# A change to a kernel

A Trainium2 kernel in raw Bass. Each change is traced through the code before it is run; then its result is given, and at the end why.

## The inputs

The reference program's inputs, by name, type and shape:

~~~text
L0_attn_x: float32 [2, 2048, 128]
L0_attn_w_q: float32 [128, 1024]
L0_attn_w_k: float32 [128, 1024]
L0_attn_w_v: float32 [128, 2048]
L0_attn_w_a: float32 [128, 16]
L0_attn_w_b: float32 [128, 16]
L0_attn_w_g: float32 [128, 2048]
L0_attn_w_out: float32 [2048, 128]
L0_attn_A_log: float32 [16]
L0_attn_dt_bias: float32 [16]
L0_attn_conv_q: float32 [1024, 4]
L0_attn_conv_k: float32 [1024, 4]
L0_attn_conv_v: float32 [2048, 4]
L0_attn_norm_w: float32 [128]
L0_ffn_wqkv: float32 [2, 128, 1536]
L0_ffn_q_scale: float32 [2, 64]
L0_ffn_k_scale: float32 [2, 64]
L0_ffn_wo: float32 [2, 512, 128]
L0_ffn_ln_g: float32 [2, 128]
L0_ffn_ln_b: float32 [2, 128]
L0_ffn_w1: float32 [2, 128, 682]
L0_ffn_b1: float32 [2, 682]
L0_ffn_w2: float32 [2, 341, 128]
L0_ffn_b2: float32 [2, 128]
L1_attn_time_maa_x: float32 [128]
L1_attn_time_maa: float32 [4, 1, 1, 128]
L1_attn_maa_w1: float32 [128, 128]
L1_attn_maa_w2: float32 [4, 32, 128]
L1_attn_decay_w1: float32 [64, 128]
L1_attn_decay_w2: float32 [64, 128]
L1_attn_aaa_w1: float32 [16, 128]
L1_attn_aaa_w2: float32 [16, 128]
L1_attn_kkk_w1: float32 [16, 128]
L1_attn_kkk_w2: float32 [16, 128]
L1_attn_gate_w1: float32 [128, 128]
L1_attn_gate_w2: float32 [128, 128]
L1_attn_ma_w1: float32 [16, 128]
L1_attn_ma_w2: float32 [16, 128]
L1_attn_mk_w1: float32 [16, 128]
L1_attn_mk_w2: float32 [16, 128]
L1_attn_time_decay: float32 [128]
L1_attn_time_faaaa: float32 [128]
L1_attn_time_aaaaa: float32 [128]
L1_attn_time_misc_a: float32 [128]
L1_attn_time_misc_k: float32 [128]
L1_attn_Wr: float32 [128, 128]
L1_attn_Wk: float32 [128, 128]
L1_attn_Wv: float32 [128, 128]
L1_attn_Wo: float32 [128, 128]
L1_attn_ln_w: float32 [128]
L1_attn_ln_b: float32 [128]
L1_ffn_wqkv: float32 [2, 128, 1536]
L1_ffn_q_scale: float32 [2, 64]
L1_ffn_k_scale: float32 [2, 64]
L1_ffn_wo: float32 [2, 512, 128]
L1_ffn_ln_g: float32 [2, 128]
L1_ffn_ln_b: float32 [2, 128]
L1_ffn_w1: float32 [2, 128, 682]
L1_ffn_b1: float32 [2, 682]
L1_ffn_w2: float32 [2, 341, 128]
L1_ffn_b2: float32 [2, 128]
~~~

## The kernel

This version passes the check below. Parts that the changes do not touch are left out, as marked.

~~~python
from contextlib import ExitStack, contextmanager
import numpy as np
import concourse.bass as bass
from concourse import mybir
F32 = mybir.dt.float32
ALU = mybir.AluOpType
ACT = mybir.ActivationFunctionType
AX_X = mybir.AxisListType.X
P = 128
B, T, D = 2, 2048, 128
NC = T // P
HALF = P // 2
# ... lines 13 to 38 left out
class Signal:
    def __init__(self, sem, per, primed=False):
        self.sem, self.per, self.primed = sem, per, primed
# ... lines 42 to 44 left out
    def now(self, turn, k=None):
        k = self.per - 1 if k is None else k
        return self.sem, turn * self.per + (self.per * self.primed + k + 1)
    def before(self, turn, k=None):
        assert self.primed
        k = self.per - 1 if k is None else k
        return self.sem, turn * self.per + (k + 1)
# ... lines 52 to 67 left out
        self.eng, self.sem, self.per, self.k, self.turn = eng, sem, per, 0, 0
# ... lines 69 to 76 left out
H, DK, DV, TAPS, G = 16, 64, 128, 4, 4
HG = H // G
QKV = 2 * H * DK + H * DV
PAD = TAPS - 1
# ... lines 81 to 110 left out
def gated_delta(nc, A, cst, xT, x1T, sems):
    names = ["w_q", "w_k", "w_v", "w_a", "w_b", "w_g", "w_out", "A_log", "dt_bias", "conv_q", "conv_k", "conv_v", "norm_w"]
    W = {n: A["L0_attn_" + n] for n in names}
    with ExitStack() as ctx:
        def sb(name, shape):
            return ctx.enter_context(nc.sbuf_tensor("gd_" + name, shape, F32))
# ... lines 117 to 123 left out
        S = sb("S", [P, H // 2, DV])
# ... lines 125 to 174 left out
        kT = sb("kT", [P, H // 2, P])
# ... lines 176 to 193 left out
        Tm, o, R = gV, decay, v
# ... lines 195 to 209 left out
        proj_mm, proj_out = sig("proj_mm", 12), sig("proj_out", 12)
# ... lines 211 to 213 left out
        kd_s = sig("k_decayed", G)
        gate_s = sig("gate_scaled", 1)
        kk_mm, nA_s = sig("kk_mm", G), sig("nA", G)
        kq_mm, PT_s = sig("kq_mm", G), sig("PT", G)
# ... lines 218 to 223 left out
        ks_mm, R_s = sig("ks_mm", G), sig("R", G)
        d_mm, dl_s = sig("d_mm", G), sig("delta", G)
        qs_mm, o1_s = sig("qs_mm", G), sig("o_state", G)
        pd_mm, o_s = sig("pd_mm", G), sig("o", G)
        s_mm, Sd_s, S_s = sig("s_mm", G), sig("S_decayed", G), sig("S", G, primed=True)
# ... lines 229 to 236 left out
        def bank(gi):
            return ps[gi][:].rearrange("p (h x) -> p h x", h=HG)
        def half(gi):
            return slice(64 * (gi % 2), 64 * (gi % 2) + 64)
        def pair(h):
            return (h // 8) * 4 + h % 4
        def even(t, h0, h1, s):
            return t[:, h0:h1].rearrange("p h (n two s) -> p h n two s", two=2, s=s)[:, :, :, 0, :]
        def diagonal(t, q):
            return t[BASE * q:BASE * (q + 1), :, BASE * q:BASE * (q + 1)]
        def of_group(gi, part):
            first = H * part + 8 * (gi // 2)
            return qk[:, first:first + 8].rearrange("p (k two) x -> p two k x", two=2)[:, gi % 2]
        def k_dec(gi):
            return of_group(gi, 0)
        with nc.Block() as block:
            @block.sync
            def _(sp):
                def turn(n):
                    sp.wait_ge(*nA_s.now(n))
                    for q in range(NB):
                        sp.dma_start(blocks_dram[q].rearrange("h k m -> k h m"), diagonal(nA, q)).then_inc(blk_out.sem, 16)
                    sp.wait_ge(*blk_out.now(n))
                    sp.dma_start(sysL.rearrange("p k m -> p (k m)"), blocks_dram.rearrange("q h k m -> (q h) (k m)")).then_inc(blk_in.sem, 16)
                    sp.wait_ge(*inv_s.now(n))
                    sp.dma_start(inverse_dram.rearrange("q h i j -> (q h) (i j)"), sysT.rearrange("p i j -> p (i j)")).then_inc(inv_out.sem, 16)
                    sp.wait_ge(*Tm_zero.now(n))
                    sp.wait_ge(*inv_out.now(n))
                    for q in range(NB):
                        sp.dma_start(diagonal(Tm, q), inverse_dram[q].rearrange("h i j -> i h j")).then_inc(T_in.sem, 16)
                with sp.Fori(0, B * NC) as n:
                    turn(n)
                sp.wait_ge(*T_in.now(B * NC - 1))
            @block.tensor
            def _(pe):
                w = lambda pair_: pe.wait_ge(*pair_)
                ident = cst[:, C_IDENT:C_IDENT + P]
                def project(n, i):
                    if 2 <= i < 4 or i >= 6:
                        w(proj_out.now(n, i - 2))
                    elif i >= 4:
                        w(t_out.now(n, i - 2))
                    for t in range(TAPS if i < 8 else 1):
                        ins = pe.matmul(ps[4 + i % 2][:], xwin[:, t:t + P] if i < 8 else xwin[:, PAD:PAD + P],
                                        taps[:, t, 512 * SLICE[i]:512 * (SLICE[i] + 1)] if i < 8 else w_g[:, 512 * (i - 8):512 * (i - 7)],
                                        start=(t == 0), stop=(t == TAPS - 1 or i >= 8))
                    ins.then_inc(proj_mm.sem, 1)
                def early(n):
                    w(win.now(n))
                    pe.matmul(ps[6][:, 0:2 * H], xwin[:, PAD:PAD + P], w_ab[:], start=True, stop=True).then_inc(ab_mm.sem, 1)
                    for i in range(4):
                        project(n, i)
                def turn_qk(n, part):
                    w((kn_s if part else qn_s).now(n))
                    for q in range(2):
                        m = 2 * (1 - part) + q
                        w(proj_out.now(n, 2 + q) if m < 2 else t_out.now(n, q))
                        for k in range(4):
                            first = H * part + 8 * q + 2 * k
                            ins = pe.transpose(ps[4 + q][:, P * k:P * (k + 1)], qk[:, first:first + 2].rearrange("p h x -> p (h x)"), ident)
                        ins.then_inc(t_mm.sem, 1)
                def k_products(n, part):
                    for g0 in range(0, G, 2):
                        w(t_out.now(n, 2 * (1 - part) + g0 // 2))
                        w(exp_s.now(n, g0 + 1) if part else nA_s.now(n, g0 + 1))
                        for k in range(HG):
                            for gi in (g0, g0 + 1):
                                at = pair(HG * gi + k)
                                ins = pe.matmul(bank(gi)[:, k], kT[half(gi), at], (kT if part else qT)[half(gi), at], start=True, stop=True)
                                if k == HG - 1:
                                    ins.then_inc((kk_mm if part else kq_mm).sem, 1)
                def decay_sums(n):
                    w(g_s.now(n))
                    pe.matmul(ps[6][:, 0:H], cst[:, C_UPTO:C_UPTO + P], g[:], start=True, stop=True)
                    pe.matmul(ps[6][:, H:2 * H], cst[:, C_ONES:C_ONES + P], g[:], start=True, stop=True).then_inc(c_mm.sem, 1)
                    for gi in range(G):
                        w(gV_s.now(n, gi)); w(yT_s.before(n, gi))
                        pe.matmul(ps[gi][:], cst[:, C_LATER:C_LATER + P], heads(gV, gi), start=True, stop=True).then_inc(log_mm.sem, 1)
                def turn_T(n, gi, level):
                    for k in range(HG):
                        ins = pe.transpose(ps[4 + gi][:, P * k:P * (k + 1)], Tm[:, HG * gi + k], ident)
                    ins.then_inc(x_mm.sem, 1)
                def late(n, b):
                    for i in range(5, 12):
# ... lines 321 to 336 stand in the diff
                            for gi in (g0, g0 + 1):
                                at = pair(HG * gi + k)
# ... lines 339 to 344 stand in the diff
                        turn_T(n, gi, 0)
                    for l, s in enumerate(LEVELS):
                        for gi in range(G):
                            w(Tl_s.now(n, G * (l - 1) + gi) if l else R_s.now(n, gi))
                            for k in range(HG):
                                h = HG * gi + k
                                if s == HALF:
                                    ins = pe.matmul(ps[gi][HALF:P, 64 * k:64 * (k + 1)], nA[:, h, HALF:P], Tm[:, h, 0:HALF], start=True, stop=True)
                                else:
                                    ins = pe.matmul(ps[gi][:, 64 * k:64 * (k + 1)], nA[:, h], even(Tm, h, h + 1, s)[:, 0], start=True, stop=True)
                            ins.then_inc(z_mm.sem, 1)
                        for gi in range(G):
                            w(z_s.now(n, G * l + gi)); w(x_s.now(n, G * l + gi))
                            for k in range(HG):
                                h = HG * gi + k
                                if s == HALF:
                                    ins = pe.matmul(ps[gi][0:HALF, 64 * k:64 * (k + 1)], Z[:, h], X[:, h, HALF:P], start=True, stop=True)
                                else:
                                    ins = pe.matmul(ps[gi][:, 64 * k:64 * (k + 1)], X[:, h], Z[:, h], start=True, stop=True)
                            ins.then_inc(tz_mm.sem, 1)
                        if s < HALF:
                            for gi in range(G):
                                w(Tl_s.now(n, G * l + gi))
                                turn_T(n, gi, l + 1)
                    for gi in range(G):
                        w(Tl_s.now(n, G * (NL - 1) + gi))
                        for k in range(HG):
                            h = HG * gi + k
                            ins = pe.matmul(bank(gi)[:, k], X[:, h], R[:, h], start=True, stop=True)
                        ins.then_inc(d_mm.sem, 1)
                    for gi in range(G):
                        w(dl_s.now(n, gi))
                        for k in range(HG):
                            h = HG * gi + k
                            ins = pe.matmul(bank(gi)[:, k], PT[:, h], delta[:, h], start=True, stop=True)
                        ins.then_inc(pd_mm.sem, 1)
                    for g0 in range(0, G, 2):
                        w(o_s.now(n, g0 + 1)); w(kd_s.now(n, g0 + 1))
                        for k in range(HG):
                            for gi in (g0, g0 + 1):
                                ins = pe.matmul(bank(gi)[half(gi), k], k_dec(gi)[:, k], delta[:, HG * gi + k], start=True, stop=True)
                                if k == HG - 1:
                                    ins.then_inc(s_mm.sem, 1)
                def turn_y(n):
                    for gi in range(G):
                        w(y_s.now(n, gi)); w(S_s.now(n, gi))
                        for k in range(HG):
                            ins = pe.transpose(bank(gi)[:, k], y[:, HG * gi + k], ident)
                        ins.then_inc(yt_mm.sem, 1)
                def output(n, groups):
                    for gi in groups:
                        w(yT_s.now(n, gi))
                        for k in range(HG):
                            h = HG * gi + k
                            ins = pe.matmul(ps[7][:, 0:P], w_out[:, h], yT[:, h], start=(h == 0), stop=(h == H - 1))
                    if G - 1 in groups:
                        ins.then_inc(out_mm.sem, 1)
                def mid(n):
                    turn_qk(n, 1)
                    decay_sums(n)
                    k_products(n, 1)
                    turn_qk(n, 0)
                    project(n, 4)
                    k_products(n, 0)
                def tail_and_mid(n):
                    turn_y(n)
                    output(n, range(0, G // 2))
                    turn_qk(n + 1, 1)
                    decay_sums(n + 1)
                    output(n, range(G // 2, G))
                    k_products(n + 1, 1)
                    turn_qk(n + 1, 0)
                    project(n + 1, 4)
                    k_products(n + 1, 0)
                with pe.Fori(0, B) as b:
                    early(b * NC)
                    mid(b * NC)
                    with pe.Fori(0, NC - 1) as c:
                        n = b * NC + c
                        late(n, b)
                        early(n + 1)
                        tail_and_mid(n)
                    late(b * NC + (NC - 1), b)
                    turn_y(b * NC + (NC - 1))
                    output(b * NC + (NC - 1), range(G))
            @block.scalar
            def _(act):
                yT_s.prime(act)
                w = lambda pair_: act.wait_ge(*pair_)
                def project(n, i):
                    w(proj_mm.now(n, i))
                    src = ps[4 + i % 2][:]
                    if i < 4:
                        dst = qk[:, 8 * SLICE[i]:8 * (SLICE[i] + 1)].rearrange("p (k two) x -> p two k x", two=2)
                        src = src.rearrange("p (two k x) -> p two k x", two=2, k=4)
                    else:
                        dst = (v[:, 4 * (i - 4):4 * (i - 3)] if i < 8 else gate[:, 4 * (i - 8):4 * (i - 7)]).rearrange("p h x -> p (h x)")
                    act.activation(dst, src, ACT.Silu).then_inc(proj_out.sem, 1)
                def early(n):
                    w(abs_s.now(n))
                    act.activation(e_ab[:], e_ab[:], ACT.Exp, scale=-1.0).then_inc(e_ab_s.sem, 1)
                    for i in range(4):
                        project(n, i)
                def copy_qk(n, part):
                    for q in range(2):
                        w(t_mm.now(n, 2 * (1 - part) + q))
                        dst = (kT if part else qT)[:, 4 * q:4 * q + 4]
                        act.activation(dst.rearrange("p h x -> p (h x)"), ps[4 + q][:], ACT.Copy).then_inc(t_out.sem, 1)
                def mid(n):
                    copy_qk(n, 1)
                    w(c_mm.now(n)); w(S_s.before(n))
                    act.activation(e_c[:], ps[6][:, 0:2 * H], ACT.Exp).then_inc(c_s.sem, 1)
                    for gi in range(G):
                        w(log_mm.now(n, gi))
                        act.activation(heads(decay, gi).rearrange("p h x -> p (h x)"), ps[gi][:], ACT.Exp).then_inc(exp_s.sem, 1)
                    copy_qk(n, 0)
                def late(n):
                    for i in range(4, 12):
                        project(n, i)
                    for gi in range(G):
                        w(qs_mm.now(n, gi)); w(kd_s.now(n, gi))
                        for k in range(HG):
                            h = HG * gi + k
                            ins = act.activation(o[:, h], ps[4 + gi][:, P * k:P * (k + 1)], ACT.Copy, scale=e_c[:, h:h + 1])
                        ins.then_inc(o1_s.sem, 1)
                    for l in range(NL):
                        for gi in range(G):
                            w(x_mm.now(n, G * l + gi))
                            act.activation(heads(X, gi).rearrange("p h x -> p (h x)"), ps[4 + gi][:], ACT.Copy).then_inc(x_s.sem, 1)
                    for gi in range(G):
                        for k in range(HG):
                            h = HG * gi + k
                            st = S[half(gi), pair(h)]
                            ins = act.activation(st, st, ACT.Copy, scale=e_c[half(gi), H + h:H + h + 1])
                        ins.then_inc(Sd_s.sem, 1)
                    for gi in range(G):
                        w(o_s.now(n, gi))
                        for k in range(HG):
                            h = HG * gi + k
                            ins = act.activation(squares[:, h], o[:, h], ACT.Square, scale=DV ** -0.5, accum_out=tmp[4][:, h:h + 1])
                        ins.then_inc(osq_s.sem, 1)
                def tail(n):
                    for gi in range(G):
                        w(yt_mm.now(n, gi))
                        act.activation(heads(yT, gi).rearrange("p h x -> p (h x)"), ps[gi][:], ACT.Copy).then_inc(yT_s.sem, 1)
                with act.Fori(0, B) as b:
                    early(b * NC)
                    mid(b * NC)
                    with act.Fori(0, NC - 1) as c:
                        n = b * NC + c
                        late(n)
                        early(n + 1)
                        tail(n)
                        mid(n + 1)
                    late(b * NC + (NC - 1))
                    tail(b * NC + (NC - 1))
            @block.vector
            def _(dve):
                for s in (S_s, out_s):
                    s.prime(dve)
                w = lambda pair_: dve.wait_ge(*pair_)
                ca, cn, ci = Chain(dve, chain_a, 19), Chain(dve, chain_n, 2), Chain(dve, chain_i, 2 * BASE - 2)
                def early(n):
                    ca.start(n)
                    w(ab_mm.now(n))
                    ca.link(dve.tensor_tensor(ab[:], ps[6][:, 0:2 * H], dtb[:], ALU.add))
                    dve.tensor_copy(e_ab[:, H:2 * H], ab[:, H:2 * H])
                    dve.scalar_tensor_tensor(e_ab[:, 0:H], ab[:, 0:H], -1.0, ab[:, 0:H], ALU.mult, ALU.max).then_inc(abs_s.sem, 1)
                def decays(n):
                    w(e_ab_s.now(n))
                    a, t0, t1, t2, t3 = e_ab[:, 0:H], *(t[:] for t in tmp[:4])
                    ca.link(dve.tensor_scalar(t0, a, 2.0, None, ALU.add))
                    ca.link(dve.reciprocal(t0, t0))
                    ca.link(dve.tensor_tensor(t1, a, t0, ALU.mult))
                    ca.link(dve.tensor_tensor(t2, t1, t1, ALU.mult))
                    ca.link(dve.tensor_scalar(t3, t2, 1.0 / 15, None, ALU.mult))
                    for m in (13, 11, 9, 7, 5, 3):
                        ca.link(dve.scalar_tensor_tensor(t3, t3, 1.0 / m, t2, ALU.add, ALU.mult))
                    ca.link(dve.scalar_tensor_tensor(t3, t3, 1.0, t1, ALU.add, ALU.mult))
                    ca.link(dve.tensor_scalar(t0, ab[:, 0:H], 0.0, None, ALU.max))
                    ca.link(dve.scalar_tensor_tensor(t0, t3, 2.0, t0, ALU.mult, ALU.add))
                    ca.link(dve.tensor_tensor(t0, t0, neg_rate[:], ALU.mult))
                    dve.tensor_scalar(g[:], t0, DECAY_FLOOR, None, ALU.max).then_inc(g_s.sem, 1)
                    ca.link(dve.tensor_scalar(t1, e_ab[:, H:2 * H], 1.0, None, ALU.add))
                    ca.link(dve.reciprocal(t2, t1))
                    ca.link(dve.tensor_scalar(n_beta[:], t2, -2.0, None, ALU.mult))
                    dve.tensor_scalar(beta[:], t2, 2.0, None, ALU.mult).then_inc(ab_out.sem, 1)
                    ca.end()
                def square_sums(n, i):
                    w(sq_s.now(n, i))
                    part = slice(0, H) if i else slice(H, 2 * H)
                    cn.link(dve.tensor_reduce(sq_sum[:, part], scratch[:].rearrange("p h (two x) -> p (h two) x", two=2)[:, part], AX_X, ALU.add))
                    if i:
                        dve.tensor_scalar(sq_sum[:, part], sq_sum[:, part], 1e-6, float(DK), ALU.add, ALU.mult).then_inc(ss_s.sem, 1)
                    else:
                        dve.tensor_scalar(sq_sum[:, part], sq_sum[:, part], 1e-6, None, ALU.add).then_inc(ss_s.sem, 1)
                def normed(n, i):
                    w(rn_s.now(n, i))
                    part = slice(0, H) if i else slice(H, 2 * H)
                    dve.tensor_tensor(qk[:, part], qk[:, part], r_norm[:, part].unsqueeze(2).to_broadcast([P, H, DK]), ALU.mult).then_inc((qn_s if i else kn_s).sem, 1)
                def norms_and_decays(n):
                    cn.start(n)
                    square_sums(n, 0)
                    decays(n)
# ... lines 549 to 552 left out
                def mid(n):
# ... lines 554 to 556 left out
                    for gi in range(G):
                        w(kk_mm.now(n, gi)); w(dec_s.now(n, gi))
                        for k in range(HG):
                            h = HG * gi + k
                            ins = dve.scalar_tensor_tensor(nA[:, h], bank(gi)[:, k], n_beta[:, h:h + 1], decay[:, h], ALU.mult, ALU.mult)
                        ins.then_inc(nA_s.sem, 1)
                    for gi in range(G):
                        w(kq_mm.now(n, gi))
                        dve.tensor_tensor(heads(PT, gi), bank(gi), heads(decay, gi), ALU.mult).then_inc(PT_s.sem, 1)
# ... lines 566 to 581 left out
                def late(n):
                    inverse(n)
                    for gi in range(G):
                        w(ks_mm.now(n, gi)); w(proj_out.now(n, 7)); w(nec_s.now(n))
                        for k in range(HG):
                            h = HG * gi + k
                            ins = dve.scalar_tensor_tensor(R[:, h], bank(gi)[:, k], n_ec[:, h:h + 1], v[:, h], ALU.mult, ALU.add)
# ... lines 589 to 602 left out
                    for gi in range(G):
                        w(d_mm.now(n, gi))
                        bb = heads(beta, gi).unsqueeze(2).to_broadcast([P, HG, DV])
                        dve.tensor_tensor(heads(delta, gi), bank(gi), bb, ALU.mult).then_inc(dl_s.sem, 1)
                    for gi in range(G):
                        w(pd_mm.now(n, gi)); w(o1_s.now(n, gi))
                        dve.tensor_tensor(heads(o, gi), bank(gi), heads(o, gi), ALU.add).then_inc(o_s.sem, 1)
                    for gi in range(G):
                        w(s_mm.now(n, gi)); w(Sd_s.now(n, gi))
                        st = S[half(gi), pair(HG * gi):pair(HG * gi) + HG]
                        dve.tensor_tensor(st, bank(gi)[half(gi)], st, ALU.add).then_inc(S_s.sem, 1)
# ... lines 614 to 629 left out
                with dve.Fori(0, B) as b:
                    w(S_s.before(b * NC))
                    dve.memset(S[:], 0.0).then_inc(zeroed, 1)
# ... lines 633 to 647 left out
            def _(pool):
# ... lines 649 to 651 left out
                def squares_of(n, i):
                    first = 0 if i else H
                    w(proj_out.now(n, 2 * i + 1))
# ... lines 655 to 675 left out
                def late(n):
                    w(t_mm.now(n)); w(dec_s.now(n))
                    for gi in range(G):
                        pool.tensor_tensor(k_dec(gi), of_group(gi, 1),
                                           heads(decay, gi)[:, :, P - 1:P].to_broadcast([P, HG, DK]), ALU.mult).then_inc(kd_s.sem, 1)
                    w(proj_out.now(n))
# ... lines 682 to 700 left out
AH, AD, WIN = 8, 64, 64
# ... lines 702 to 723 left out
def rope_table():
    f = np.float32
    half = np.arange(0, AD, 2, dtype=f)
    inv = f(1.0) / np.power(f(10000.0), half / f(AD)).astype(f)
# ... lines 728 to 730 left out
    base = (half + f(0.4 * AD)) / f(1.4 * AD)
# ... lines 732 to 742 left out
class LocalAttention:
    def __init__(self, nc, sems):
# ... lines 745 to 754 left out
        self.kT, self.qT, self.v = sig("kT", 1, True), sig("qT", 1, True), sig("v", 2, True)
# ... lines 756 to 771 left out
    def prime(self, eng, name):
# ... lines 773 to 775 left out
        elif name == "scalar":
            self.kT.prime(eng)
# ... lines 778 to 788 left out
class AttentionTiles:
    def __init__(self, nc, ctx, pre):
        def sb(name, shape):
            return [ctx.enter_context(nc.sbuf_tensor(f"{pre}{name}{i}", shape, F32)) for i in range(2)]
# ... lines 793 to 797 left out
        self.qT, self.kT = sb("qT", [P, AH // 2, P]), sb("kT", [P, AH // 2, KEYS])
# ... lines 799 to 802 left out
        self.mhalf = ctx.enter_context(nc.sbuf_tensor(pre + "mhalf", [P, AH], F32))
# ... lines 804 to 809 left out
    def clear_halos(self, eng):
        for b in range(2):
            eng.memset(self.vs[b][0:WIN, :, 0:AD], 0.0)
            eng.memset(self.kT[b][:, :, 0:WIN], 0.0)
# ... lines 814 to 826 left out
def ffn_block(nc, A, cst, pre, xo, xa, sems, norm_of, norm_tag, pads):
    la = LocalAttention(nc, sems)
    W = {n: A[pre + n] for n in ("wqkv", "scales", "wo", "w1", "second", "vectors")}
    with ExitStack() as ctx:
        def sb(name, shape):
            return ctx.enter_context(nc.sbuf_tensor(pre + "sb_" + name, shape, F32))
# ... lines 833 to 890 left out
    def __init__(self, sem, per, primed=False):
        self.sem, self.per, self.ahead = sem, per, 2 * per * primed
# ... lines 893 to 895 left out
    def now(self, tile, k=None):
        k = self.per - 1 if k is None else k
        return self.sem, tile * self.per + (self.ahead + k + 1)
# ... lines 899 to 902 left out
def attention_layer(nc, cst, xin, xout, la, tiles, masks, rope, wqkv, wo, ps, layer, beside):
    turn0 = layer * NC
    hT, sq, t1, t2, v, vs, ss, r, sf = (tiles.hT, tiles.sq, tiles.t1, tiles.t2, tiles.v, tiles.vs, tiles.ss, tiles.r, tiles.sf)
    qT, kT, s, pT, mx, nb, rs, o, oT, mhalf = (tiles.qT, tiles.kT, tiles.s, tiles.pT, tiles.mx, tiles.nb, tiles.rs, tiles.o, tiles.oT, tiles.mhalf)
# ... lines 907 to 910 left out
    half = lambda i: slice(64 * i, 64 * i + 64)
    at = lambda b, c, shift=0: bass.ds(c * P + (b * (PAD + T) + PAD - shift), P)
# ... lines 913 to 925 left out
    with nc.Block() as block:
# ... lines 927 to 952 left out
        def _(pe):
            w = lambda x: pe.wait_ge(*x)
            def project_k(b, c):
# ... lines 956 to 958 left out
                w(la.h.now(t)); w(la.kT.ago(t, 1))
# ... lines 960 to 987 left out
            def scores(b, c):
# ... lines 989 to 991 left out
                w(la.kT.now(t)); w(la.qT.now(t))
                w(la.masked.ago(t, 1))
                for k in range(4):
                    for i in range(2):
                        for wd in range(2):
                            rows = half(wd) if k or i or wd else slice(0, P)
                            ins = pe.matmul(ps_s[i][rows, P * k:P * (k + 1)], qT[b][half(i), k, rows],
                                            kT[b][half(i), k, WIN * wd:WIN * wd + P], start=True, stop=True)
# ... lines 1000 to 1009 left out
            def values(b, c, i):
# ... lines 1011 to 1014 left out
                for k in range(4):
                    for wd in range(2):
                        ins = pe.matmul(gathered(i)[half(wd), k], pT[b][:, i, k, half(wd)], (v if wd else vs)[b][:, 2 * k + i], start=True, stop=True)
# ... lines 1018 to 1049 left out
        def _(act):
            w = lambda x: act.wait_ge(*x)
            def shifted(b, c):
# ... lines 1053 to 1055 left out
                act.activation(hT[b][0:64], xin[0:64, at(b, c)], ACT.Copy)
                act.activation(hT[b][64:128], xin[64:128, at(b, c, 1)], ACT.Copy).then_inc(la.h.sem, 1)
# ... lines 1058 to 1072 left out
            def copy_k(b, c):
# ... lines 1074 to 1077 left out
                act.activation(kT[b][:, :, WIN:KEYS], ps_k[:].rearrange("p (h x) -> p h x", h=4), ACT.Copy).then_inc(la.kT.sem, 1)
# ... lines 1079 to 1121 left out
        def _(dve):
# ... lines 1123 to 1177 left out
            def keep_k(b, c):
                if outside(c):
                    return
                dve.tensor_copy(kT[b][:, :, 0:WIN], kT[b][:, :, P:P + WIN]).then_inc(la.kh.sem, 1)
# ... lines 1182 to 1196 left out
            def residual(b, c):
# ... lines 1198 to 1200 left out
                dve.tensor_tensor(xout[:, at(b, c)], ps_o[:, 0:P], xin[:, at(b, c)], ALU.add).then_inc(la.xo.sem, 1)
# ... lines 1202 to 1213 left out
FW = 512
def feed_forward(nc, cst, xin, xout, la, w1, w2, vecs, L, layer, pre, beside):
    turn0 = layer * (T // FW)
    with ExitStack() as ctx:
        def sb(name, shape):
            return [ctx.enter_context(nc.sbuf_tensor(f"{pre}f_{name}{i}", shape, F32)) for i in range(2)]
# ... lines 1220 to 1224 left out
        at = lambda b, c, shift=0: slice(c * FW + (b * (PAD + T) + PAD - shift), (c + 1) * FW + (b * (PAD + T) + PAD - shift))
        with nc.Block() as block:
# ... lines 1227 to 1241 left out
            def _(pe):
                w = lambda x: pe.wait_ge(*x)
                pe.wait_ge(la.f_loaded, (layer + 1) * (16 * 3))
                for c in range(T // FW):
# ... lines 1246 to 1259 left out
                    for b in range(2):
                        w(la.f_hn.now(n, b))
                        for k, (lo, hi) in enumerate(HID_CUTS):
                            if k == 1:
                                w(la.f_xo.before(n, b))
# ... lines 1265 to 1274 left out
            def _(act):
                w = lambda x: act.wait_ge(*x)
                act.wait_ge(la.f_loaded, (layer + 1) * (16 * 3))
                for c in range(T // FW):
                    n = turn0 + c
                    for b in range(2):
                        w(la.f_a_mm.before(n, 3 * b + 2))
                        act.activation(h[b][0:64], xin[0:64, at(b, c)], ACT.Copy)
                        act.activation(h[b][64:128], xin[64:128, at(b, c, 1)], ACT.Copy).then_inc(la.f_h.sem, 1)
# ... lines 1284 to 1291 left out
            def _(dve):
                w = lambda x: dve.wait_ge(*x)
                dve.wait_ge(la.f_loaded, (layer + 1) * (16 * 3))
                for c in range(T // FW):
# ... lines 1296 to 1313 left out
                    for b in range(2):
                        w(la.f_out.now(n, b))
                        dve.scalar_tensor_tensor(xout[:, at(b, c)], L[b][2][:], vecs[:, 2:3], xin[:, at(b, c)], ALU.add, ALU.add).then_inc(la.f_xo.sem, 1)
                    if c == 1:
                        beside.vector_late(dve)
def post_norm(nc, cst, terms, dst, sems, tag, also, pads, beside):
    n = B * (T // FW)
    with ExitStack() as ctx:
        def sb(name, shape):
            return [ctx.enter_context(nc.sbuf_tensor(f"{tag}{name}{i}", shape, F32)) for i in range(n)]
        x, sq = sb("x", [P, FW]), sb("sq", [P, FW])
        var, rstd = sb("var", [P, FW // P]), sb("rstd", [P, FW // P])
        mhalf = ctx.enter_context(nc.sbuf_tensor(tag + "mhalf", [P, FW // P], F32))
        ps = [ctx.enter_context(nc.psum_tensor(f"{tag}ps{i}", [P, 512], F32)) for i in range(n)]
        ones, ident = cst[:, C_ONES:C_ONES + P], cst[:, C_IDENT:C_IDENT + P]
        at = lambda i: slice(FW * (i // B) + (i % B) * (PAD + T) + PAD, FW * (i // B + 1) + (i % B) * (PAD + T) + PAD)
# ... lines 1330 to 1332 left out
        with nc.Block() as block:
# ... lines 1334 to 1353 left out
            def _(act):
# ... lines 1355 to 1358 left out
                if also is not None:
                    for i in range(n):
                        act.wait_ge(done, i + 1)
                        act.activation(also[:, at(i)], dst[:, at(i)], ACT.Copy)
# ... lines 1363 to 1374 left out
            def _(dve):
                beside.vector(dve)
                for i in range(n):
                    if len(terms) == 2:
                        dve.tensor_tensor(x[i][:], terms[0][:, at(i)], terms[1][:, at(i)], ALU.add).then_inc(summed, 1)
                    else:
                        dve.tensor_copy(x[i][:], terms[0][:, at(i)]).then_inc(summed, 1)
# ... lines 1382 to 1388 left out
                for i in range(n):
                    dve.wait_ge(spread, i + 1)
                    dve.tensor_tensor(dst[:, at(i)], ps[i][:], x[i][:], ALU.mult).then_inc(done, 1)
RH, RS = 16, 8
# ... lines 1393 to 1396 left out
CB = T // CS
# ... lines 1398 to 1415 left out
def wkv_weights(inputs):
# ... lines 1417 to 1420 left out
    for m, at, n in ((HW, 0, "decay_w1"), (HW, 64, "aaa_w1"), (HW, 96, "ma_w1"), (HK, 0, "kkk_w1"), (HK, 32, "mk_w1")):
        stage[at:at + len(W[n]), m] = W[n]
    for m, at, n in ((0, 0, "decay_w2"), (1, 64, "aaa_w2"), (1, 96, "ma_w2"), (2, 0, "kkk_w2"), (2, 32, "mk_w2")):
        low2[at:at + len(W[n]), m] = W[n]
# ... lines 1425 to 1428 left out
def wkv_mixer(nc, A, cst, xin, xout, spare, weights):
    with ExitStack() as ctx:
        def sb(name, shape):
            return ctx.enter_context(nc.sbuf_tensor("wkv_" + name, shape, F32))
# ... lines 1433 to 1441 left out
        with ExitStack() as c2:
            S = c2.enter_context(nc.sbuf_tensor("wkv_S", [P, B, 2 * RS, CB], F32))
            with phase_semaphores(nc) as s2:
                wkv_steps(nc, A, cst, xp, fA, fB, fK, vT, cum, S, s2)
            with phase_semaphores(nc) as s3:
                wkv_outputs(nc, cst, xin, xout, xp, fA, fK, vT, gT, bon, S, WoT, lnv, s3)
def wkv_factors(nc, weights, cst, xin, xp, fA, fB, fK, vT, gT, bon, cum, sems):
    FT = FW // CB
    with ExitStack() as ctx:
        def sb(name, shape):
            return ctx.enter_context(nc.sbuf_tensor("wf_" + name, shape, F32))
# ... lines 1453 to 1504 left out
        with nc.Block() as block:
            @block.tensor
            def _(pe):
                w = lambda s: pe.wait_ge(*s)
                for c in range(T // FW):
                    for b in range(2):
                        w(mix_s.now(c, b)); w(outB.before(c, b))
                        pe.matmul(L[b][0][:], wT[:, MAA], mix[b][:], start=True, stop=True).then_inc(mix_mm.sem, 1)
                    for b in range(2):
                        w(lo_s.now(c, b)); w(bon_s.before(c, b))
# ... lines 1515 to 1588 left out
            def _(dve):
# ... lines 1590 to 1592 left out
                for c in range(T // FW):
                    for b in range(2):
                        w(outQ.before(c, b))
# ... lines 1596 to 1681 left out
def wkv_steps(nc, A, cst, xp, fA, fB, fK, vT, cum, S, sems):
    with ExitStack() as ctx:
        def sb(name, shape):
            return ctx.enter_context(nc.sbuf_tensor("ws_" + name, shape, F32))
# ... lines 1686 to 1701 left out
        at = lambda t: slice(CB * t, CB * (t + 1))
        rows = lambda t, b, n, s: t[:, b, at(s)].unsqueeze(1).to_broadcast([P, n, CB])
        with nc.Block() as block:
# ... lines 1705 to 1709 left out
            def _(pool):
                for b in range(B):
                    pool.memset(S[:, b, 0:RS], 0.0).then_inc(started, 1)
                for s in range(CS):
                    pool.wait_ge(vk_s, 2 * s + 2)
                    for b in range(B):
# ... lines 1716 to 1718 left out
                        pool.tensor_tensor(S[:, b, 0:RS], S[:, b, 0:RS], vk[:, :, b], ALU.add).then_inc(d_s, 1)
            @block.tensor
            def _(pe):
                def spread_v(s):
                    for i in range(RS):
                        if s and i % 4 == 0:
                            pe.wait_ge(vk_s, 2 * (s - 1) + i // 4 + 1)
                        ins = pe.matmul(ps_v[i // 4][:, i % 4], sel[:, W_VSEL + P * i:W_VSEL + P * (i + 1)], v4[:, :, at(s)], start=True, stop=True)
# ... lines 1727 to 1751 left out
            def _(act):
                for b in range(B):
                    act.activation(e_end[:, b], cum[b][:, 8 * CB:9 * CB], ACT.Exp, scale=-KAPPA).then_inc(ends, 1)
                for s in range(CS):
                    act.wait_ge(y_mm, s + 1)
                    act.activation(xp[:, :, at(s)], ps_y[:, 0], ACT.Copy)
                    act.activation(a4[:, :, at(s)], ps_y[:, 1], ACT.Copy).then_inc(y_s, 1)
            @block.vector
            def _(dve):
                def prod_q(s):
                    if s:
                        dve.wait_ge(y_mm, s)
                    for b in range(B):
                        dve.tensor_tensor(pq[:, b], S[:, b], rows(xp, b, 2 * RS, s), ALU.mult).then_inc(q_s, 1)
                dve.wait_ge(heads_in, 16)
                for b in range(B):
                    dve.tensor_copy(S[:, b, RS:2 * RS], sel[:, W_EYE:W_EYE + RS].unsqueeze(2).to_broadcast([P, RS, CB])).then_inc(started, 1)
                dve.wait_ge(started, 4)
                for s in range(CS):
                    for b in range(B):
                        if s:
                            dve.wait_ge(c_s, 2 * (s - 1) + b + 1)
                        dve.tensor_tensor(pa[b][:], S[:, b], rows(a4, b, 2 * RS, s), ALU.mult).then_inc(a_s, 1)
                    if s:
                        prod_q(s - 1)
                    for i in range(2):
# ... lines 1778 to 1780 left out
                        dve.tensor_tensor(vk[:, 4 * i:4 * i + 4], ps_v[i][:], k4[:, :, at(s)].unsqueeze(1).to_broadcast([P, 4, B, CB]), ALU.mult).then_inc(vk_s, 1)
# ... lines 1782 to 1784 left out
                    for b in range(B):
                        dve.wait_ge(u_s, 2 * s + b + 1); dve.wait_ge(d_s, 2 * s + b + 1)
                        dve.tensor_tensor(S[:, b], S[:, b], ub[b][:], ALU.add).then_inc(c_s, 1)
                dve.wait_ge(c_s, 2 * CS)
                prod_q(CS - 1)
                for b in range(B):
                    dve.wait_ge(ends, b + 1)
                    dve.tensor_tensor(S[:, b], S[:, b], e_end[:, b].unsqueeze(1).to_broadcast([P, 2 * RS, CB]), ALU.mult)
def wkv_outputs(nc, cst, xin, xout, xp, fA, fK, vT, gT, bon, S, WoT, lnv, sems):
    with ExitStack() as ctx:
        def sb(name, shape):
            return ctx.enter_context(nc.sbuf_tensor("wo_" + name, shape, F32))
# ... lines 1797 to 1823 left out
        with nc.Block() as block:
            @block.vector
            def _(dve):
                def spread_M(k, b):
# ... lines 1828 to 1830 left out
                    src = S[:, b, RS:2 * RS, chunks(k)].rearrange("p j c -> p c j").unsqueeze(2).to_broadcast([P, BLK, RH, RS])
# ... lines 1832 to 1876 left out
            def _(pe):
# ... lines 1878 to 1886 left out
                def advance(k, j):
# ... lines 1888 to 1891 left out
                    pe.matmul(out, ident, S[:, :, 0:RS, c], start=True, stop=False)
# ... lines 1893 to 2025 left out
def build(nc, A, out):
    with ExitStack() as ctx:
        cst = ctx.enter_context(nc.sbuf_tensor("cst", [P, C_END], F32))
        def activations(name):
            return ctx.enter_context(nc.sbuf_tensor(name, [P, B, PAD + T], F32))
# ... lines 2031 to 2061 left out
    arrays.update(constants=constant_table(), rope=rope_table(), masks=mask_table(), wkv_constants=wkv_table())
    arrays.update(wkv_weights=np.ascontiguousarray(wkv_weights(inputs)))
# ... lines 2064 to 2071 left out
~~~

## The check

Each version is built for the chip and then run in the instruction-level simulator with its race detector on. The run must end, and the outputs must be finite and agree with the reference within bounds. A version can fail by a data race, a semaphore race, a deadlock, NaN or inf, wrong values, a read of memory that it has not written, or a refusal by the build. The simulator fills memory that was never written with NaN and refuses most reads of bytes that still belong to an earlier tile.

## Change 1, to the kernel above

~~~diff
--- before.py
+++ after.py
@@ -321,16 +321,8 @@
                         project(n, i)
                     pe.wait_ge(zeroed, b + 1)
                     for g0 in range(0, G, 2):
-                        w(PT_s.now(n, g0 + 1)); w(S_s.before(n, g0 + 1))
-                        for k in range(HG):
-                            for gi in (g0, g0 + 1):
-                                at = pair(HG * gi + k)
-                                ins = pe.matmul(bank(gi)[:, k], kT[half(gi), at], S[half(gi), at], start=True, stop=True)
-                                if k == HG - 1:
-                                    ins.then_inc(ks_mm.sem, 1)
-                    for g0 in range(0, G, 2):
                         if g0 == 0:
-                            w(proj_out.now(n, 11))
+                            w(proj_out.now(n, 11)); w(S_s.before(n))
                         else:
                             w(c_s.now(n)); w(out_s.before(n))
                         for k in range(HG):
@@ -339,6 +331,14 @@
                                 ins = pe.matmul(ps[4 + gi][:, P * k:P * (k + 1)], qT[half(gi), at], S[half(gi), at], start=True, stop=True)
                                 if k == HG - 1:
                                     ins.then_inc(qs_mm.sem, 1)
+                    for g0 in range(0, G, 2):
+                        w(PT_s.now(n, g0 + 1))
+                        for k in range(HG):
+                            for gi in (g0, g0 + 1):
+                                at = pair(HG * gi + k)
+                                ins = pe.matmul(bank(gi)[:, k], kT[half(gi), at], S[half(gi), at], start=True, stop=True)
+                                if k == HG - 1:
+                                    ins.then_inc(ks_mm.sem, 1)
                     w(T_in.now(n))
                     for gi in range(G):
                         w(o1_s.now(n, gi))
~~~

### Trace

1. The diff in order.
   - Hunk 1a removes the k·S product block from its place before the q·S block in PE `late`. It read `kT` and `S`, wrote `ps[0..3]` and incremented `ks_mm`. Its waits `PT_s.now(n, g0 + 1)` and `S_s.before(n, g0 + 1)` go with it.
   - Hunk 1b: the q·S block (reads `qT`, `S`; writes `ps[4..7]`; increments `qs_mm`) gains `S_s.before(n)` at g0 = 0.
   - Hunk 2 puts the k·S block back after q·S, with `PT_s.now(n, g0 + 1)` only.

2. Is `S` complete when q·S reads it? `S_s` is primed with per 4, so `before(n)` takes k = 3 and asks for 4n+4. Turn 0 needs 4, from the prime. Turn 1 needs 8, which all four `S_s` increments of turn 0 supply. Turn 31 needs 128. `pe.wait_ge(zeroed, b + 1)` still precedes the block, so the memset of each batch is covered. Both product blocks follow this wait on the one PE queue, so dropping the per-group form loses nothing.

3. Are banks 4 to 7 free earlier? `ps[4]` and `ps[5]` hold projections; `proj_out.now(n, 11)` means count 12(n+1), so ACT has read the last ones. `ps[6]` holds the decay sums read by the `e_c` activation, and `c_s.now(n)` covers that read. `ps[7]` is guarded by `out_s.before(n)`. All three waits remain ahead of the writes. Closed for the printed readers.

4. Are banks 0 to 3 safe for the moved k·S? DVE reads `bank(gi)` for PT, and `PT_s.now(n, 1)` asks 4n+2, then `PT_s.now(n, 3)` asks 4n+4. Those waits stand directly before the matmuls. The level loop waits `R_s` before overwriting them. This one holds.

5. Can the swap close a cycle? PE now reaches `out_s.before(n)` before it issues k·S. DVE needs `ks_mm` for R. The lines where `out_s` is incremented are left out, so their place relative to R is not printed. At n = 0 the prime supplies it. PT itself needs only `kq_mm`, issued in `mid`. No cycle appears in printed lines.

6. What else did the removed `PT_s` wait order? The line `Tm, o, R = gV, decay, v` makes `o` the same buffer as `decay`. ACT in `late` runs `w(qs_mm.now(n, gi)); w(kd_s.now(n, gi))` and then writes `o[:, h]` from `ps[4 + gi]`. DVE in `mid` runs `dve.tensor_tensor(heads(PT, gi), bank(gi), heads(decay, gi), ALU.mult)`. For gi = 0 both touch heads 0 to 3 of one SBUF buffer, a read against a write on different engines.

7. The old chain at turn 0: PE waits `PT_s` >= 2, issues k·S of groups 0 and 1, then waits `PT_s` >= 4, and only then issues q·S. So `qs_mm` = 1 implied all four PT reads done. The new chain: q·S of groups 0 and 1 follows `zeroed`, `proj_out` = 12 and `S_s` >= 4. None of these comes after PT of turn 0.

8. Could another wait order it?
   - `kd_s`: Pool waits `t_mm.now(n)` and `dec_s.now(n)` and reads `decay` itself. `t_mm` is PE transposes issued before `k_products(n, 0)`, hence before PT has its input. `dec_s` must be met before DVE forms nA, so it precedes PT.
   - PE `k_products(n, 0)` waits `nA_s.now(n, g0 + 1)`. That orders the nA reads of `decay`, not the PT reads.
   - ACT `project(n, 4..11)` waits only `proj_mm`, and the PE side waits `proj_out` and `t_out`; neither comes from DVE.
   - `S_s.before(n)` concerns turn n-1.
   - `T_in` and the moved `PT_s` waits come later on PE than the q·S increments.
   - `out_s.before(n)` precedes only groups 2 and 3, and at n = 0 is satisfied by the prime.

   So groups 0 and 1 have no ordering at any turn, and at turn 0 groups 2 and 3 have none either.

9. Does elapsed time help? ACT has eight projections to finish before its `o` writes, so PT may usually be over by then and the values may come out right. The Trainium skill's overview says engines run in parallel and synchronize only through semaphores; the elapsed work supplies no edge from PT to ACT's write.

10. Middle turn 5: `PT_s` >= 22 for groups 0 and 1 is now awaited after `qs_mm` has risen to 22. The last turn, 31, has the same shape. The missing edge recurs every turn.

11. Ranking: the `decay`/`o` write-after-read race exists on every schedule and is first met at turn 0. The `out_s` question in step 5 is unsupported by printed lines. The expected result is a data race report between the DVE PT read of `decay` and the ACT copy into `o`.

Verdict before the run: it fails with a data race (chance of passing: 5 in 100).

### Result

The version failed with a data race.

~~~text
RaceCondition: Single-core race (core 0)
WRITE(gd_decay) without proper synchronization with prior op READ(gd_decay) which is DVE instruction #78, but this WRITE is only synchronized with DVE instructions through #77.
Prior Instruction I-1937 : DVE TensorTensor wait:S[gd_kq_mm]>=R[DVE_tmp_1906] out=[dt.float32@gd_scratch_set:[[2048, 128], [1, 512]]] in=[dt.float32@gd_ps0_set:[[512, 128], [1, 512]], dt.float32@gd_decay_set:[[2048, 128], [1, 512]]] op=AluOpType.mult  update:S[gd_PT]++1
Current Instruction I-1475 : ACT Activation wait:S[gd_k_decayed]>=R[Activation_tmp_1471] out=[dt.float32@gd_decay_set:[[2048, 128], [1, 128]]] in=[dt.float32@gd_ps4_set:[[512, 128], [1, 128]], 0, dt.float32@gd_e_c_set:[[32, 128], [1, 1]], 0] func=ActivationFunctionType.Copy 
~~~

## Trying a fix

Steps 6 to 8 found this fault. DVE #78, I-1937, is the group 0 PT read of `gd_decay`; ACT I-1475 writes that buffer as `o`, synchronized through #77. The ACT copy needs `PT_s` per group; waiting there leaves q·S first.

~~~diff
--- before.py
+++ after.py
@@ -463,5 +463,5 @@
                         project(n, i)
                     for gi in range(G):
-                        w(qs_mm.now(n, gi)); w(kd_s.now(n, gi))
+                        w(qs_mm.now(n, gi)); w(kd_s.now(n, gi)); w(PT_s.now(n, gi))
                         for k in range(HG):
                             h = HG * gi + k
~~~

ACT now waits for 4n+gi+1 on `PT_s` before it overwrites the heads that PT of that group read. PT needs only `kq_mm` from `mid`, so no printed cycle appears. Increments for later groups follow the counted ones on DVE, and those of the next turn follow `o1_s` through PE. The left-out place of the `out_s` increment and left-out buffer aliases remain the risk, which is small beside the closed edge. Chance of passing: 88 in 100.

The patched version passed the check.

The pass confirms that ACT's wait orders the copy after PT and that no deadlock follows in the simulator; the patched version was not run on a chip. The patch cures the fault and keeps q·S first, giving up only ACT's freedom to copy before PT. By the printed lines `PT_s.now(n, g0 + 1)` before q·S on PE would also order the copy; that form was not run. In the forecast, "PT needs only `kq_mm`" names the wait on the PT line and omits the `kk_mm` and `dec_s` waits that DVE meets before it in `mid`; none of them depends on ACT's copy of that turn.

## Why change 1 failed

The deciding rule, that engines run in parallel and are ordered only by semaphores, comes from the Trainium skill's architecture overview. Before the change, the `PT_s` waits of the k·S block stood ahead of q·S on PE and so protected ACT's copy through `qs_mm`; the change moved them behind the q·S increments. A chip would be exposed too: a late PT could multiply by `o` values. No version was run on a chip, so such corruption was not observed.

The trace in hindsight. The forecast before the run was right, and by the reported cause. Steps 6 to 8 decided it and hold: the alias, the old chain through PE, and the search for another wait. Recounted: `S_s` 4, 8 and 128; `PT_s` 2 and 4 at turn 0; 22 at turn 5, where `qs_mm` is 22 after groups 0 and 1; the moved wait also stands behind groups 2 and 3, which bring it to 24. Step 5 rested on left-out `out_s` lines; the patched version keeps the swapped order and `out_s.before(n)`, so in the simulator no deadlock follows. The bank reuse in steps 3 and 4 passes there as well. The message does not print the turn, so turn 0 stays likely.

To carry over. When matmul blocks are reordered on PE together with their waits, check what each moved wait also guaranteed to engines that wait on the later block's semaphore, above all where one buffer has two names such as `decay` and `o`.
